# A change to a kernel

A Trainium2 kernel in Tile. Each change is traced through the code before it is run; then its result is given, and at the end why.

## The inputs

From the reference program:

~~~python
kernel_name = 'mk_xattn_seq_d2_seqx_r2_eb1a96'
~~~

The reference program's inputs, by name, type and shape:

~~~text
x: float32 [4, 1024, 1024]
ctx_2048: float32 [4, 64, 1024]
mask_Bx1xSxS2_ff0: float32 [4, 1, 1024, 64]
mask_BxS2_bf1: bool [4, 64]
L0_xattn_Wq: float32 [1024, 1024]
L0_xattn_bq: float32 [1024]
L0_xattn_Wk: float32 [1024, 256]
L0_xattn_bk: float32 [256]
L0_xattn_Wv: float32 [1024, 256]
L0_xattn_bv: float32 [256]
L0_xattn_Wo: float32 [1024, 1024]
L0_xattn_bo: float32 [1024]
L0_xattn_gamma: float32 [1024]
L0_xattn_beta: float32 [1024]
L1_xattn_Wq: float32 [1024, 1024]
L1_xattn_Wk: float32 [1024, 1024]
L1_xattn_Wv: float32 [1024, 1024]
L1_xattn_Wo: float32 [1024, 1024]
L1_xattn_ln_gamma: float32 [1024]
L1_xattn_ln_beta: float32 [1024]
L1_xattn_gate: float32 [1]
~~~

## The kernel

This version passes the check below.

~~~python
from contextlib import ExitStack
import concourse.bass as bass
import concourse.tile as tile
from concourse import mybir
from concourse.masks import make_identity
from concourse._compat import with_exitstack
F32 = mybir.dt.float32
U8 = mybir.dt.uint8
AF = mybir.ActivationFunctionType
ALU = mybir.AluOpType
AX = mybir.AxisListType
P = 128
H = 1024
KC = H // P
HK = KC // 2
HW = H // 2
B = 4
L = 1024
S = 64
NTOK = B * L
SUB = 8
TB = SUB * P
HT = TB // 2
NSUB = NTOK // P
NBLK = NTOK // TB
NPAIR = NSUB // 2
Q = 32
NQ = P // Q
QW = H // NQ
PPB = NPAIR // B
SCALE0 = 1.0 / 32.0**0.5
SCALE1 = 64.0**-0.5
EPS0 = 1e-6
EPS1 = 1e-5
MASKED = -3.0e38
LEAST_MAX = -1.0e38
@with_exitstack
def tile_two_cross_attentions(
    ctx: ExitStack,
    tc: tile.TileContext,
    x: bass.AP,
    cx: bass.AP,
    mask0: bass.AP,
    mask1: bass.AP,
    wq0: bass.AP,
    bq0: bass.AP,
    wk0: bass.AP,
    bk0: bass.AP,
    wv0: bass.AP,
    bv0: bass.AP,
    wo0: bass.AP,
    bo0: bass.AP,
    gamma0: bass.AP,
    beta0: bass.AP,
    wq1: bass.AP,
    wk1: bass.AP,
    wv1: bass.AP,
    wo1: bass.AP,
    gamma1: bass.AP,
    beta1: bass.AP,
    gate: bass.AP,
    y: bass.AP,
):
    nc = tc.nc
    def sub_ap(t):
        return slice(t * P, (t + 1) * P)
    const = ctx.enter_context(tc.tile_pool(name="const", bufs=1))
    dram = ctx.enter_context(tc.tile_pool(name="dram", bufs=1, space=bass.MemoryType.DRAM))
    wpool = ctx.enter_context(tc.tile_pool(name="weights", bufs=7))
    small = ctx.enter_context(tc.tile_pool(name="small", bufs=4))
    ps_wx = ctx.enter_context(tc.tile_pool(name="ps_wx", bufs=4, space=bass.MemoryType.PSUM))
    ps_one = ctx.enter_context(tc.tile_pool(name="ps_one", bufs=2, space=bass.MemoryType.PSUM))
    ps_big = ctx.enter_context(tc.tile_pool(name="ps_big", bufs=1, space=bass.MemoryType.PSUM))
    def big():
        return ps_big.tile([P, 1024], F32, tag="big", name="big")
    def one():
        return ps_one.tile([P, 512], F32, tag="one", name="one")
    def wx():
        return ps_wx.tile([P, 512], F32, tag="wx", name="wx")
    x1 = [dram.tile([2 * P, H], F32, tag=f"x1_{t}", name=f"x1_{t}") for t in range(NPAIR)]
    p1 = [dram.tile([2 * P, H], F32, tag=f"p1_{t}", name=f"p1_{t}") for t in range(NPAIR)]
    xTd = {t: dram.tile([P, KC, TB], F32, tag=f"xT_{t}", name=f"xTd_{t}") for t in range(2, NBLK)}
    oTd = [dram.tile([P, KC, 2 * P], F32, tag=f"oT_{t}", name=f"oTd_{t}") for t in range(NPAIR)]
    qTd = [dram.tile([P, KC, TB], F32, tag=f"qT_{t}", name=f"qTd_{t}") for t in range(NBLK)]
    v0d = dram.tile([B * S, 256], F32, tag="v0d", name="v0d")
    kTd = dram.tile([P, KC, B * S], F32, tag="kTd", name="kTd")
    vTd = dram.tile([P, KC, B * S], F32, tag="vTd", name="vTd")
    ad = dram.tile([B, H, H], F32, tag="ad", name="ad")
    bd = dram.tile([B, H, H], F32, tag="bd", name="bd")
    def open_pool(stack, name, bufs, side="left"):
        return stack.enter_context(tc.tile_pool(name=name, bufs=bufs, side=side, reuse_waits="tile"))
    def new_block(tag, name):
        return wpool.tile([P, HK, HW], F32, tag=tag, name=name)
    def block_of(w, i, j, tag, name, turned=False):
        t = new_block(tag, name)
        cols = slice(j * HW, (j + 1) * HW)
        if turned:
            rows = w.rearrange("(a k j) o -> a j k o", a=NQ, j=Q)
            for a in range(NQ):
                nc.sync.dma_start(
                    out=t[a * Q : (a + 1) * Q], in_=rows[a, :, i * HK : (i + 1) * HK, cols]
                )
        else:
            nc.sync.dma_start(
                out=t, in_=w[i * HW : (i + 1) * HW, cols].rearrange("(k p) o -> p k o", p=P)
            )
        return t
    def left_weight(w, tag, name):
        r = {"A11": block_of(w, 0, 0, tag, f"{name}_A11", True)}
        r["S2"] = new_block(tag, f"{name}_S2")
        r["S3"] = block_of(w, 0, 1, tag, f"{name}_A21", True)
        r["S1"] = new_block(tag, f"{name}_S1")
        r["S4"] = new_block(tag, f"{name}_S4")
        r["A22"] = block_of(w, 1, 1, tag, f"{name}_A22", True)
        r["A12"] = block_of(w, 1, 0, tag, f"{name}_A12", True)
        tt = nc.vector.tensor_tensor
        return r, [
            lambda: tt(r["S1"], r["S3"], r["A22"], ALU.add),
            lambda: tt(r["S3"], r["A11"], r["S3"], ALU.subtract),
            lambda: tt(r["S2"], r["S1"], r["A11"], ALU.subtract),
            lambda: tt(r["S4"], r["A12"], r["S2"], ALU.subtract),
        ]
    def right_sums(r):
        tt = nc.vector.tensor_tensor
        return [
            lambda: tt(r["T1"], r["T1"], r["B11"], ALU.subtract),
            lambda: tt(r["T2"], r["B22"], r["T1"], ALU.subtract),
            lambda: tt(r["T3"], r["T2"], r["B11"], ALU.subtract),
            lambda: tt(r["N4"], r["B21"], r["T2"], ALU.subtract),
        ]
    def right_weight(w, tag, name, turned=False):
        r = {"B11": block_of(w, 0, 0, tag, f"{name}_B11", turned)}
        r["T1"] = block_of(w, 0, 1, tag, f"{name}_B12", turned)
        r["B22"] = block_of(w, 1, 1, tag, f"{name}_B22", turned)
        r["B21"] = block_of(w, 1, 0, tag, f"{name}_B21", turned)
        for n in ("T3", "T2", "N4"):
            r[n] = new_block(tag, f"{name}_{n}")
        return r, right_sums(r)
    def run(steps):
        for s in steps:
            s()
    attention = ExitStack()
    kv0pool = open_pool(attention, "kv0", 1, "right")
    rows_cm = ExitStack()
    xpool = open_pool(rows_cm, "xrows", 4, "right")
    stpool = open_pool(rows_cm, "xturned", 2, "right")
    scratch_cm = ExitStack()
    scratch = open_pool(scratch_cm, "scratch", 1)
    cnat = []
    for i in range(2):
        t = scratch.tile([P, H], F32, tag="cnat", name=f"ctx_{i}", bufs=2)
        nc.sync.dma_start(out=t, in_=cx[i * P : (i + 1) * P, :])
        cnat.append(t)
    wkv0 = []
    for w, n in ((wk0, "wk0"), (wv0, "wv0")):
        t = wpool.tile([P, KC, 256], F32, tag="wb", name=n)
        nc.sync.dma_start(out=t, in_=w.rearrange("(k p) o -> p k o", p=P))
        wkv0.append(t)
    def constant(ap, shape, name, dt=F32, pool=const):
        t = pool.tile(shape, dt, tag=name, name=name)
        nc.sync.dma_start(out=t, in_=ap)
        return t
    bk_sb = constant(bk0, [P, 2], "bk")
    bv_sb = constant(bv0.partition_broadcast(P), [P, 256], "bv", F32, scratch)
    bq_sb = constant(bq0, [P, KC], "bq")
    gamma1_sb = constant(gamma1, [P, KC], "gamma1")
    beta1_sb = constant(beta1, [P, KC], "beta1")
    mask1_sb = constant(mask1.partition_broadcast(P), [P, B, S], "mask1", U8)
    gate_sb = constant(gate.partition_broadcast(P), [P, 1], "gate")
    w1k = {(i, j): block_of(wk1, i, j, "wb", f"wk1_{i}{j}") for j in range(2) for i in range(2)}
    w1v = {(i, j): block_of(wv1, i, j, "wb", f"wv1_{i}{j}") for j in range(2) for i in range(2)}
    w_q, w_q_sums = left_weight(wq0, "wa", "wq0")
    def load_quarters(t, rows, queue=nc.sync):
        v = rows.rearrange("(u i) (a w) -> a i u w", i=Q, a=NQ)
        for a in range(NQ):
            queue.dma_start(out=t[a * Q : (a + 1) * Q], in_=v[a])
    def pair_rows(blk, i):
        if blk is None:
            return None
        xq = xpool.tile([P, 2 * NQ, QW], F32, tag="x", name=f"xq{blk}_{i}")
        at = blk * TB + i * 2 * P
        load_quarters(xq, x[at : at + 2 * P, :])
        return xq
    later = [(blk, i) for blk in xTd for i in range(4)]
    order = [(0, i) for i in range(4)] + later + [(1, i) for i in range(4)] + [(None, 0)] * 3
    ahead = [pair_rows(*order.pop(0)) for _ in range(3)]
    def next_rows():
        ahead.append(pair_rows(*order.pop(0)))
        return ahead.pop(0)
    ident = const.tile([P, P], F32, tag="ident", name="ident")
    make_identity(nc, ident)
    key_bias = const.tile([P, B, S], F32, tag="kbias", name="key_bias")
    nc.vector.tensor_copy(key_bias, mask1_sb)
    nc.vector.tensor_scalar(key_bias, key_bias, 1.0, -MASKED, ALU.subtract, ALU.mult)
    def normalize_steps(t, eps, name, late=False):
        st = small.tile([P, 2, 6], F32, tag="st", name=f"st_{name}")
        mv = small.tile([P, 2], F32, tag="mv", name=f"mv_{name}")
        rstd = small.tile([P, 1], F32, tag="rstd", name=f"rstd_{name}")
        def stats(i):
            r = nc.vector.bn_stats(st[:, i, :], t[:, i * 512 : (i + 1) * 512])
            if late:
                tc.keep_in_program_order(r)
        def deviation():
            nc.vector.bn_aggr(mv, st.rearrange("p a b -> p (a b)"))
            nc.vector.tensor_scalar(rstd, mv[:, 1:2], eps, None, ALU.add)
            nc.scalar.activation(rstd, rstd, AF.Sqrt)
        def scale():
            nc.vector.reciprocal(rstd, rstd)
            nc.vector.tensor_scalar(t, t, mv[:, 0:1], rstd, ALU.subtract, ALU.mult)
        return [lambda: stats(0), lambda: stats(1), deviation, scale]
    def transpose_ctx(layer):
        ct = scratch.tile([P, KC, B * S], F32, tag="ct", name=f"ctxT{layer}", bufs=2)
        for k in range(KC):
            ps = one() if k % 2 else wx()
            for i in range(2):
                nc.tensor.transpose(ps[:, i * P : (i + 1) * P], cnat[i][:, sub_ap(k)], ident)
            if layer == 0 and k % 2:
                nc.scalar.copy(ct[:, k, :], ps[:, 0:256])
            elif layer == 0:
                nc.vector.tensor_copy(ct[:, k, :], ps[:, 0:256])
            else:
                nc.vector.tensor_scalar(
                    ct[:, k, :], ps[:, 0:256], gamma1_sb[:, k : k + 1], beta1_sb[:, k : k + 1],
                    ALU.mult, ALU.add,
                )
        return ct
    kv0 = kv0pool.tile([P, 2048], F32, tag="kv0", name="kv0")
    nc.gpsimd.memset(kv0, 0.0)
    k0bd = kv0[:, 0:1024].rearrange("p (b c n) -> p b c n", b=B, c=2)
    v0bd = kv0[:, 1024:2048].rearrange("p (b c i n) -> p b c i n", b=B, c=2, i=2)
    ct = transpose_ctx(0)
    for c in range(2):
        ps = one()
        for k in range(KC):
            nc.tensor.matmul(
                ps[:, 0:256], wkv0[0][:, k, sub_ap(c)], ct[:, k, :], start=(k == 0), stop=(k == KC - 1)
            )
        for j in range(4):
            q = slice(j * 32, (j + 1) * 32)
            nc.vector.tensor_scalar(
                k0bd[q, :, c, (j % 2) * S : (j % 2 + 1) * S], ps[q, 0:256].rearrange("p (b s) -> p b s", b=B),
                bk_sb[q, c : c + 1], None, ALU.add,
            )
    for i in range(2):
        run(normalize_steps(cnat[i], EPS1, f"ctx{i}", True))
    for bb in range(2):
        ps = one()
        for k in range(KC):
            nc.tensor.matmul(
                ps[:, 0:256], ct[:, k, sub_ap(bb)], wkv0[1][:, k, :],
                start=(k == 0), stop=(k == KC - 1),
            )
        v = scratch.tile([P, 256], F32, tag="v0", name=f"v0_{bb}", bufs=2)
        nc.vector.tensor_tensor(v, ps[:, 0:256], bv_sb, ALU.add)
        nc.sync.dma_start(out=v0d[sub_ap(bb), :], in_=v)
    for e in range(2):
        for i in range(2):
            j = 2 * i + e
            for c in range(2):
                at = c * P + j * 32
                nc.sync.dma_start(
                    out=v0bd[e * S : (e + 1) * S, :, c, i, e * 32 : (e + 1) * 32],
                    in_=v0d[:, at : at + 32].rearrange("(b s) d -> s b d", b=B),
                )
    ct = transpose_ctx(1)
    kv1 = []
    for w, dst, n in ((w1k, kTd, "k1"), (w1v, vTd, "v1")):
        kvT = stpool.tile([P, KC, B * S], F32, tag="st", name=n)
        for c in range(KC):
            ps = one() if c % 2 else wx()
            for k in range(KC):
                nc.tensor.matmul(
                    ps[:, 0:256], w[k // HK, c // HK][:, k % HK, sub_ap(c % HK)], ct[:, k, :],
                    start=(k == 0), stop=(k == KC - 1),
                )
            nc.scalar.copy(kvT[:, c, :], ps[:, 0:256])
        kv1.append((dst, kvT))
    tanh_gate = const.tile([P, 1], F32, tag="tanh", name="tanh_gate")
    nc.scalar.activation(tanh_gate, gate_sb, AF.Tanh)
    run(w_q_sums)
    def two():
        b = big()
        return [b[:, 0:512], b[:, 512:1024]]
    def turn(nat, dst, banks=None):
        for h in range(2):
            ps = banks[h] if banks else one()
            for k in range(HK):
                nc.tensor.transpose(ps[:, sub_ap(k)], nat[:, sub_ap(h * HK + k)], ident)
            nc.scalar.copy(dst(h), ps.rearrange("p (k l) -> p k l", k=HK))
    def turn_quarters(t, dst, ks):
        k0, k1 = ks
        nc.vector.transpose(
            dst.rearrange("p k (u i) -> p k u i", i=Q),
            t[:, :, k0 * Q : k1 * Q].rearrange("p u (k j) -> p k u j", j=Q),
        )
    def left_out(o, pool, name):
        a11, a21 = o[:, 0:HK, 0:P], o[:, 0:HK, P : 2 * P]
        a12, a22 = o[:, HK:KC, 0:P], o[:, HK:KC, P : 2 * P]
        s = {n: pool.tile([P, HK, P], F32, tag=n, name=f"{n}_{name}") for n in ("S1", "S2", "S4")}
        nc.vector.tensor_tensor(s["S1"], a21, a22, ALU.add)
        nc.vector.tensor_tensor(s["S2"], s["S1"], a11, ALU.subtract)
        nc.vector.tensor_tensor(a21, a11, a21, ALU.subtract)
        nc.vector.tensor_tensor(s["S4"], a12, s["S2"], ALU.subtract)
        return {"A11": a11, "A12": a12, "A22": a22, "S3": a21, **s}
    def project(a, w, r, fill, bias=None):
        fresh = set()
        def product(bank, s, m, first, last):
            for k in range(HK):
                nc.tensor.matmul(
                    bank, a[s][:, k, :], w[m][:, k, :],
                    start=first and k == 0, stop=last and k == HK - 1, skip_group_check=True,
                )
        def add(u, n, bank):
            at = r[u][:, n * 512 : (n + 1) * 512]
            if bias is None or (u, n) in fresh:
                nc.vector.tensor_tensor(at, bank, at, ALU.add)
            else:
                fresh.add((u, n))
                at = at.rearrange("p (h s) -> p h s", s=S)
                nc.vector.tensor_tensor(
                    at, bank.rearrange("p (h s) -> p h s", s=S),
                    bias.unsqueeze(1).to_broadcast([P, 512 // S, S]), ALU.add,
                )
        share = -(-len(fill) // 7)
        def others():
            for _ in range(min(share, len(fill))):
                fill.pop(0)()
        X, V = wx(), wx()
        product(X, "A11", "B11", True, False)
        add(0, 0, X)
        others()
        product(X, "S2", "T2", False, False)
        add(1, 0, X)
        others()
        product(V, "S3", "T3", True, False)
        add(1, 1, V)
        others()
        product(X, "S1", "T1", False, False)
        add(1, 1, X)
        others()
        product(X, "S4", "B22", False, True)
        add(0, 1, X)
        others()
        product(V, "A22", "N4", False, True)
        add(1, 0, V)
        others()
        W = wx()
        product(W, "A12", "B21", True, True)
        add(0, 0, W)
        others()
    def softmax_front(s, floor, name):
        mx = small.tile([P, 16], F32, tag="mx", name=f"mx_{name}")
        def largest():
            nc.vector.tensor_reduce(mx, s, AX.X, ALU.max)
            if floor:
                nc.vector.tensor_scalar(mx, mx, LEAST_MAX, None, ALU.max)
        def powers():
            nc.vector.tensor_tensor(s, s, mx.unsqueeze(2).to_broadcast([P, 16, S]), ALU.subtract)
            nc.scalar.activation(s, s, AF.Exp)
        return [largest, powers]
    def softmax_back(s, name, by_chunk=None):
        sm = small.tile([P, 16], F32, tag="sm", name=f"sm_{name}")
        def total():
            nc.vector.tensor_reduce(sm, s, AX.X, ALU.add)
            nc.vector.reciprocal(sm, sm)
        def divide():
            if by_chunk is None:
                nc.vector.tensor_tensor(s, s, sm.unsqueeze(2).to_broadcast([P, 16, S]), ALU.mult)
                return
            for a in range(NQ):
                h = slice(a * 4, (a + 1) * 4)
                nc.vector.tensor_tensor(
                    by_chunk.rearrange("p (c e a j) -> p a c e j", e=2, a=NQ, j=Q)[:, a],
                    s[:, h].rearrange("p c (e j) -> p c e j", e=2),
                    sm[:, h].unsqueeze(2).unsqueeze(3).to_broadcast([P, 4, 2, Q]),
                    ALU.mult,
                )
        return [total, divide]
    scratch_cm.close()
    queries_cm = ExitStack()
    etmp = open_pool(queries_cm, "etmp", 2)
    def rows0(blk):
        r = {
            n: new_block("wb", f"x{n}_{blk}") for n in ("B11", "B21", "T1", "B22", "T3", "T2", "N4")
        }
        taken = []
        def load(n):
            h, u = {"B11": (0, 0), "T1": (0, 1), "B22": (1, 1), "B21": (1, 0)}[n]
            nc.sync.dma_start(
                out=r[n], in_=xTd[blk][:, h * HK : (h + 1) * HK, u * HT : (u + 1) * HT]
            )
        def fill(n):
            h, u = {"B11": (0, 0), "T1": (0, 1), "B22": (1, 1), "B21": (1, 0)}[n]
            for i in range(2):
                if len(taken) <= 2 * u + i:
                    taken.append(next_rows())
                turn_quarters(
                    taken[2 * u + i], r[n][:, :, i * 2 * P : (i + 1) * 2 * P],
                    (h * HK, (h + 1) * HK),
                )
        f = load if blk in xTd else fill
        sums = right_sums(r)
        def b22():
            f("B22")
            run(sums[:3])
        def b21():
            f("B21")
            sums[3]()
        return r, {21: lambda: f("B11"), 24: lambda: f("T1"), 25: b22, 27: b21}
    def store_turned(blk, i):
        xq = next_rows()
        st = stpool.tile([P, KC, 2 * P], F32, tag="st", name=f"st{blk}_{i}")
        for h in range(2):
            turn_quarters(xq, st[:, h * HK : (h + 1) * HK, :], (h * HK, (h + 1) * HK))
        nc.sync.dma_start(out=xTd[blk][:, :, i * 2 * P : (i + 1) * 2 * P], in_=st)
    def query_steps(blk, rows):
        tmp = {}
        def product(bank, a, b, i, first, last):
            for k in range(HK):
                nc.tensor.matmul(
                    bank, w_q[a][:, k, sub_ap(i)], rows[b][:, k, :],
                    start=first and k == 0, stop=last and k == HK - 1, skip_group_check=True,
                )
        def keep(name, bank, i, h):
            t = tmp[name] = etmp.tile([P, HT], F32, tag=name, name=f"{name}_{blk}_{i}")
            m = h * HK + i
            nc.scalar.activation(t, bank, AF.Identity, bias=bq_sb[:, m : m + 1])
        def put(name, i, h, u):
            nc.sync.dma_start(out=qTd[blk][:, h * HK + i, u * HT : (u + 1) * HT], in_=tmp[name])
        def add(name, bank, i, h, u):
            nc.vector.tensor_tensor(tmp[name], bank, tmp[name], ALU.add)
            put(name, i, h, u)
        def p1(i):
            X = tmp["X"] = wx()
            product(X, "A11", "B11", i, True, False)
            keep("e", X, i, 0)
        def p2(i):
            W = wx()
            product(W, "A12", "B21", i, True, True)
            add("e", W, i, 0, 0)
        def p6(i):
            product(tmp["X"], "S2", "T2", i, False, False)
            keep("z", tmp["X"], i, 1)
        def p7(i):
            V = tmp["V"] = wx()
            product(V, "S3", "T3", i, True, False)
        def p5(i):
            product(tmp["X"], "S1", "T1", i, False, False)
            keep("u", tmp["X"], i, 1)
            add("u", tmp["V"], i, 1, 1)
        def p4(i):
            product(tmp["V"], "A22", "N4", i, False, True)
            add("z", tmp["V"], i, 1, 0)
        def p3(i):
            product(tmp["X"], "S4", "B22", i, False, True)
            keep("f", tmp["X"], i, 0)
            put("f", i, 0, 1)
        return [lambda i=i, p=p: p(i) for i in range(HK) for p in (p1, p6, p7, p5, p3, p4, p2)]
    probs = {}
    def attend0(t):
        b = t * P // L
        q = qpool.tile([P, KC, P], F32, tag="q", name=f"q0_{t}")
        nc.sync.dma_start(out=q, in_=qTd[t // SUB][:, :, sub_ap(t % SUB)])
        m = small.tile([P, S], F32, tag="m0", name=f"m0_{t}")
        nc.sync.dma_start(out=m, in_=mask0[sub_ap(t), :])
        def front(c):
            ps = big()
            for g in range(4):
                for i in range(2):
                    on, at = slice(i * 64, (i + 1) * 64), i * 512 + g * P
                    nc.tensor.matmul(
                        ps[:, at : at + P], q[on, c * 4 + g, :], k0bd[on, b, c, :],
                        start=True, stop=True,
                    )
            s = probs[t, c] = spool.tile([P, 16, S], F32, tag="s", name=f"s0_{t}_{c}")
            nc.vector.scalar_tensor_tensor(
                s, ps.rearrange("p (h s) -> p h s", h=16), SCALE0,
                m.unsqueeze(1).to_broadcast([P, 16, S]), ALU.mult, ALU.add,
            )
            run(softmax_front(s, False, f"0_{t}_{c}"))
        def back(c):
            run(softmax_back(probs[t, c], f"0_{t}_{c}"))
        return front, back
    def outputs0(t):
        b = t * P // L
        oT = opool.tile([P, KC, P], F32, tag="oT", name=f"oT0_{t}")
        pTs = {}
        def flip(c):
            p = probs.pop((t, c)).rearrange("p h s -> p (h s)")
            pT = pTs[c] = ppool.tile([P, 2, 512], F32, tag="pT", name=f"pT0_{t}_{c}")
            for i in range(2):
                ps = one()
                for g in range(4):
                    at = i * 512 + g * P
                    nc.tensor.transpose(ps[:, sub_ap(g)], p[:, at : at + P], ident)
                nc.scalar.copy(pT[:, i, :], ps)
        def values(c):
            ps = one()
            for i in range(2):
                nc.tensor.matmul(
                    ps[i * 64 : (i + 1) * 64, :], v0bd[:, b, c, i, :], pTs[c][:, i, :],
                    start=True, stop=True,
                )
            nc.scalar.copy(oT[:, c * 4 : (c + 1) * 4, :].rearrange("p g l -> p (g l)"), ps)
            if c == 1:
                nc.sync.dma_start(out=oTd[t // 2][:, :, sub_ap(t % 2)], in_=oT)
        return flip, values
    def mix(t, others):
        front, back = attend0(t)
        o = iter(others)
        def other():
            step = next(o, None)
            if step:
                step()
        front(0)
        other()
        front(1)
        back(0)
        other()
        if t:
            flip, values = outputs0(t - 1)
            flip(0)
        back(1)
        other()
        if t:
            flip(1)
        other()
        if t:
            values(0)
            values(1)
        for step in o:
            step()
    rows, fills = rows0(0)
    run(fills.values())
    steps = query_steps(0, rows)
    rows, fills = rows0(1)
    for n, step in enumerate(steps):
        step()
        if n % 5 in (0, 3) and later:
            store_turned(*later.pop(0))
        if n == 2:
            for dst, kvT in kv1:
                nc.sync.dma_start(out=dst, in_=kvT)
        if n in fills:
            fills[n]()
    rows_cm.close()
    qpool = open_pool(attention, "q0", 2, "right")
    spool = open_pool(attention, "scores", 4, "right")
    ppool = open_pool(attention, "probsT", 3, "right")
    opool = open_pool(attention, "outT", 2, "right")
    for blk in range(NBLK - 1):
        steps = query_steps(blk + 1, rows)
        if blk + 2 < NBLK:
            rows, fills = rows0(blk + 2)
            def both(n, fills=fills, steps=steps):
                steps[n]()
                if n in fills:
                    fills[n]()
            steps = [lambda n=n: both(n) for n in range(28)]
        for i in range(SUB):
            lo, hi = i * 7 // 2, (i + 1) * 7 // 2
            mix(blk * SUB + i, steps[lo:hi] if i < SUB - 1 else steps[lo:])
    queries_cm.close()
    fold_cm = ExitStack()
    fold = open_pool(fold_cm, "fold", 1)
    early_cm = ExitStack()
    early = open_pool(early_cm, "early", 1)
    def chunk(w, k, name):
        t = wpool.tile([P, H], F32, tag="wb", name=f"{name}_{k}")
        nc.sync.dma_start(out=t, in_=w[sub_ap(k), :])
        return t
    def folded_queries(kT, wch, k):
        wT = wpool.tile([P, KC, P], F32, tag="wb", name=f"wq1T_{k}")
        st = [wpool.tile([P, B, 512], F32, tag="wb", name=f"a_{k}_{n}") for n in range(2)]
        def first():
            turn(wch, lambda h: wT[:, h * HK : (h + 1) * HK, :])
        def heads(cc):
            banks = [wx(), wx()]
            for c2 in range(2):
                c = 2 * cc + c2
                for e in range(2):
                    q = slice(e * S, (e + 1) * S)
                    nc.tensor.matmul(
                        banks[e][:, c2 * 256 : (c2 + 1) * 256], wT[q, c, :], kT[q, c, :],
                        start=True, stop=True,
                    )
            at = st[cc // 2].rearrange("p b (c e s) -> p c e b s", e=2, s=S)
            for e in range(2):
                for c2 in range(2):
                    nc.scalar.activation(
                        at[:, (cc % 2) * 2 + c2, e],
                        banks[e][:, c2 * 256 : (c2 + 1) * 256].rearrange("p (b s) -> p b s", b=B),
                        AF.Copy, scale=SCALE1,
                    )
            if cc % 2:
                n = cc // 2
                nc.sync.dma_start(
                    out=ad[:, sub_ap(k), n * 512 : (n + 1) * 512].rearrange("b p o -> p b o"), in_=st[n]
                )
        return [first] + [lambda cc=cc: heads(cc) for cc in range(4)]
    def folded_values(vT, wch, c):
        def keys(bp):
            st = wpool.tile([P, 2, H], F32, tag="wb", name=f"b_{c}_{bp}")
            for n in range(2):
                banks = two() if n else [one(), one()]
                for e in range(2):
                    q = slice(e * S, (e + 1) * S)
                    nc.tensor.matmul(
                        banks[e], vT[q, c, sub_ap(bp)], wch[q, n * 512 : (n + 1) * 512],
                        start=True, stop=True,
                    )
                for e in range(2):
                    nc.scalar.activation(
                        st[:, e, n * 512 : (n + 1) * 512], banks[e], AF.Copy, scale=tanh_gate[:, 0:1]
                    )
            for b2 in range(2):
                nc.sync.dma_start(
                    out=bd[bp * 2 + b2, sub_ap(c), :].rearrange("(e s) o -> s e o", e=2),
                    in_=st[b2 * S : (b2 + 1) * S],
                )
        return [lambda bp=bp: keys(bp) for bp in range(2)]
    def load_outputs(pair):
        o = (o2pool if pair else early).tile([P, KC, 2 * P], F32, tag="o2", name=f"o2_{pair}")
        nc.sync.dma_start(out=o, in_=oTd[pair])
        r = []
        for u in range(2):
            t = pair * 2 + u
            ru = (rpool.tile([P, H], F32, tag="r", name=f"r_{t}") if pair
                  else early.tile([P, H], F32, tag="r", name=f"r_{t}", bufs=2))
            nc.sync.dma_start(out=ru, in_=x[sub_ap(t), :])
            nc.gpsimd.tensor_tensor(ru, ru, bo_sb, ALU.add)
            r.append(ru)
        return o, r
    kT = fold.tile([P, KC, B * S], F32, tag="kvT", name="kT")
    nc.sync.dma_start(out=kT, in_=kTd)
    wch = chunk(wq1, 0, "wq1")
    w_o, w_o_sums = right_weight(wo0, "wa", "wo0")
    bo_sb = constant(bo0.partition_broadcast(P), [P, H], "bo", F32, fold)
    for i in range(SUB):
        ahead = chunk(wq1, i + 1, "wq1") if i + 1 < KC else None
        mix((NBLK - 1) * SUB + i, folded_queries(kT, wch, i))
        wch = ahead
        if i == 3:
            run(w_o_sums)
        if i == 5:
            first_outputs = load_outputs(0)
    flip, values = outputs0(NSUB - 1)
    for part in (flip, values):
        for c in range(2):
            part(c)
    attention.close()
    last_cm = ExitStack()
    inner = ExitStack()
    lpool = open_pool(inner, "left", 1, "right")
    o2pool = open_pool(inner, "o2", 2, "right")
    stage = ExitStack()
    rpool = open_pool(stage, "res", 6, "right")
    c2 = open_pool(stage, "const2", 1, "right")
    gamma0_sb, beta0_sb = (
        constant(ap.partition_broadcast(P), [P, H], n, F32, c2)
        for ap, n in ((gamma0, "gamma0"), (beta0, "beta0"))
    )
    vT = fold.tile([P, KC, B * S], F32, tag="kvT", name="vT")
    nc.sync.dma_start(out=vT, in_=vTd)
    def close_rows(pair, r):
        def last(u):
            t = pair * 2 + u
            nc.gpsimd.tensor_tensor(r[u], r[u], gamma0_sb, ALU.mult)
            nc.gpsimd.tensor_tensor(r[u], r[u], beta0_sb, ALU.add)
            nc.sync.dma_start(out=x1[pair][sub_ap(u), :], in_=r[u])
        steps = []
        for u in range(2):
            steps += normalize_steps(r[u], EPS0, f"0_{pair * 2 + u}") + [lambda u=u: last(u)]
        return steps
    lefts = {}
    def load_x1(pair):
        xq = xqpool.tile([P, 2 * NQ, QW], F32, tag="xq", name=f"xq1_{pair}")
        load_quarters(xq, x1[pair])
        return xq
    def turn_x1(pair, xq, pool=None, tag="xT"):
        xT = (pool or xTpool).tile([P, KC, 2 * P], F32, tag=tag, name=f"xT_{pair}")
        def half(h):
            turn_quarters(xq, xT[:, h * HK : (h + 1) * HK, :], (h * HK, (h + 1) * HK))
        def blocks():
            lefts[pair] = left_out(xT, lpool if pool else lxpool, f"x_{pair}")
        return [lambda: half(0), lambda: half(1), blocks]
    fill = []
    ahead = first_outputs
    wch = chunk(wo1, 0, "wo1")
    for pair in range(NPAIR):
        o, r = ahead
        a = left_out(o, lpool, f"0_{pair}")
        if pair + 1 < NPAIR:
            ahead = load_outputs(pair + 1)
        if pair < KC:
            ahead_w = chunk(wo1, pair + 1, "wo1") if pair + 1 < KC else None
            fill += folded_values(vT, wch, pair)
            wch = ahead_w
        if pair == KC + 1:
            w_a, w_a_sums = right_weight(ad[0], "wb", "a0", True)
        if pair in (NPAIR - 3, NPAIR - 2):
            fill += w_a_sums[0:2] if pair == NPAIR - 3 else w_a_sums[2:4]
        if pair == 2:
            early_cm.close()
            xTpool = open_pool(last_cm, "x1T", 1)
            lxpool = open_pool(last_cm, "leftx", 1)
            xqpool = open_pool(last_cm, "x1q", 1)
        if pair == NPAIR - 4:
            xq = load_x1(1)
        if pair == NPAIR - 3:
            fill += turn_x1(1, xq)
        project(a, w_o, r, fill)
        fill = close_rows(pair, r)
        if pair == NPAIR - 2:
            xq = load_x1(0)
            turned = turn_x1(0, xq, o2pool, "o2")
            fill += turned[:2]
    w_b, w_b_sums = right_weight(bd[0], "wa", "b0", True)
    turned[2]()
    xq = load_x1(2)
    run(fill)
    stage.close()
    spool = open_pool(last_cm, "scores1", 4)
    pqpool = open_pool(last_cm, "p1q", 1)
    scores = {}
    def score(pair, fill):
        if pair:
            s = [spool.tile([P, H], F32, tag="s", name=f"s1_{pair}_{u}") for u in range(2)]
        else:
            both = o2pool.tile([P, 2, H], F32, tag="o2", name="s1_0")
            s = [both[:, u] for u in range(2)]
        project(lefts.pop(pair), w_a, s, fill, key_bias[:, pair // PPB, :])
        scores[pair] = [su.rearrange("p (h s) -> p h s", s=S) for su in s]
    def softmax1(pair):
        s = scores[pair]
        steps = []
        if pair in (0, NPAIR - 1):
            at_once[pair] = pqpool.tile([P, 2, H], F32, tag="pq", name=f"pn_{pair}")
        for u in range(2):
            steps += softmax_front(s[u], True, f"1_{pair}_{u}")
        for u in range(2):
            total, divide = softmax_back(
                s[u], f"1_{pair}_{u}", at_once[pair][:, u] if pair in at_once else None
            )
            def end(u=u, total=total, divide=divide):
                total()
                divide()
                if pair not in at_once:
                    nc.scalar.dma_start(
                        out=p1[pair][sub_ap(u), :], in_=s[u].rearrange("p h s -> p (h s)")
                    )
            steps.append(end)
        return steps
    def new_pT(pair):
        return ppool.tile([P, KC, 2 * P], F32, tag="pT", name=f"pT1_{pair}")
    def turn_at_once(pair):
        pT = new_pT(pair)
        del scores[pair]
        for u in range(2):
            turn(
                at_once[pair][:, u], lambda h: pT[:, h * HK : (h + 1) * HK, sub_ap(u)],
                two() if u else None,
            )
        return left_out(pT, lppool, f"p_{pair}")
    probs1 = {}
    at_once = {}
    def turn_p(pair):
        scores.pop(pair)
        pq = pqpool.tile([P, 2 * NQ, QW], F32, tag="pq", name=f"pq_{pair}")
        load_quarters(pq, p1[pair], nc.scalar)
        pT = new_pT(pair)
        def half(h):
            turn_quarters(pq, pT[:, h * HK : (h + 1) * HK, :], (h * HK, (h + 1) * HK))
        def blocks():
            probs1[pair] = left_out(pT, lppool, f"p_{pair}")
        return [lambda: half(0), lambda: half(1), blocks]
    score(0, [])
    score(1, softmax1(0) + w_b_sums)
    inner.close()
    ppool = open_pool(last_cm, "probsT1", 1, "right")
    lppool = open_pool(last_cm, "leftp", 1, "right")
    rpool = open_pool(last_cm, "res1", 4, "right")
    probs1[0] = turn_at_once(0)
    for pair in range(NPAIR):
        r = []
        for u in range(2):
            ru = rpool.tile([P, H], F32, tag="r", name=f"r1_{pair}_{u}")
            nc.sync.dma_start(out=ru, in_=x1[pair][sub_ap(u), :])
            r.append(ru)
        fill = []
        if pair + 2 < NPAIR:
            fill += turn_x1(pair + 2, xq)
        if pair + 1 < NPAIR:
            fill += softmax1(pair + 1)
        if (pair + 2) % PPB == 0 and pair + 2 < NPAIR:
            b = (pair + 2) // PPB
            w_a, w_a_sums = right_weight(ad[b], "wb", f"a{b}", True)
            fill += w_a_sums
        project(probs1.pop(pair), w_b, r, fill)
        if (pair + 1) % PPB == 0 and pair + 1 < NPAIR:
            b = (pair + 1) // PPB
            w_b, w_b_sums = right_weight(bd[b], "wa", f"b{b}", True)
        else:
            w_b_sums = []
        for u in range(2):
            nc.sync.dma_start(out=y[(pair * 2 + u) * P : (pair * 2 + u + 1) * P, :], in_=r[u])
        if pair + 3 < NPAIR:
            xq = load_x1(pair + 3)
        if pair + 2 < NPAIR:
            score(pair + 2, w_b_sums[:3] + turn_p(pair + 1) + w_b_sums[3:])
        elif pair + 1 < NPAIR:
            probs1[pair + 1] = turn_at_once(pair + 1)
    last_cm.close()
    fold_cm.close()
def kernel(**inputs):
    import numpy as np
    import concourse.bacc as bacc
    from concourse.bass_utils import run_bass_kernel_spmd
    given = {k: np.asarray(v) for k, v in inputs.items()}
    def heads0(a, axis):
        shape = a.shape
        a = a.reshape(*shape[:axis], 2, 4, 4, 32, *shape[axis + 1 :])
        return np.swapaxes(a, axis + 1, axis + 2).reshape(shape)
    def columns(a):
        return a.reshape(-1, P).T
    ins = {
        "x": given["x"].reshape(NTOK, H),
        "ctx": given["ctx_2048"].reshape(B * S, H),
        "mask0": given["mask_Bx1xSxS2_ff0"].reshape(NTOK, S),
        "mask1": given["mask_BxS2_bf1"],
        "wq0": heads0(given["L0_xattn_Wq"], 1),
        "bq0": columns(heads0(given["L0_xattn_bq"], 0)),
        "wk0": given["L0_xattn_Wk"],
        "bk0": columns(given["L0_xattn_bk"]),
        "wv0": given["L0_xattn_Wv"],
        "bv0": given["L0_xattn_bv"],
        "wo0": heads0(given["L0_xattn_Wo"], 0),
        "bo0": given["L0_xattn_bo"],
        "gamma0": given["L0_xattn_gamma"],
        "beta0": given["L0_xattn_beta"],
        "wq1": given["L1_xattn_Wq"].T,
        "wk1": given["L1_xattn_Wk"].T,
        "wv1": given["L1_xattn_Wv"].T,
        "wo1": given["L1_xattn_Wo"].T,
        "gamma1": columns(given["L1_xattn_ln_gamma"]),
        "beta1": columns(given["L1_xattn_ln_beta"]),
        "gate": given["L1_xattn_gate"],
    }
    nc = bacc.Bacc("TRN2", target_bir_lowering=False, num_devices=1)
    arrays, args = {}, []
    for name, a in ins.items():
        a = np.ascontiguousarray(a)
        arrays[f"in_{name}_dram"] = a
        args.append(
            nc.dram_tensor(f"in_{name}_dram", a.shape, mybir.dt.from_np(a.dtype), kind="ExternalInput").ap()
        )
    args.append(nc.dram_tensor("out_dram", (NTOK, H), F32, kind="ExternalOutput").ap())
    with tile.TileContext(nc) as tc:
        tile_two_cross_attentions(tc, *args)
    r = run_bass_kernel_spmd(nc, [arrays], core_ids=[0])
    return r.results[0]["out_dram"].reshape(B, L, H)
~~~

## The check

Each version is built for the chip and then run in the instruction-level simulator with its race detector on. The run must end, and the outputs must be finite and agree with the reference within bounds. A version can fail by a data race, a semaphore race, a deadlock, NaN or inf, wrong values, a read of memory that it has not written, or a refusal by the build. The simulator fills memory that was never written with NaN and refuses most reads of bytes that still belong to an earlier tile. Tile gives a tile its slot at its first write; tiles of one tag take their slots in the order in which the code first writes them, while other ready work may be reordered; a deadlock over slots is found when the kernel is built. The race detector takes semaphore waits and drains, with what follows from them, as order. Queue order serves between TensorE's matmuls and transposes, except in the row-tile case below; on another engine it does not order a compute instruction's write after an earlier compute instruction's read, whatever the distance. It also counts as data races, when nothing orders them, two engines on one PSUM bank and 32-partition quadrant, reads included; two matmuls from different row tiles of one tiling mode into one bank and quadrant; and two Pool instructions in which different Q7 cores both read or both write the same 16 partitions, the cores being counted from each operand's start partition. A wait on an engine's compute instruction covers its earlier compute instructions. Most reads of SBUF or PSUM bytes last written under another tensor's name are refused, padding included.

## Change 1, to the kernel above

~~~diff
--- before.py
+++ after.py
@@ -302,7 +302,7 @@
         nc.vector.tensor_tensor(a21, a11, a21, ALU.subtract)
         nc.vector.tensor_tensor(s["S4"], a12, s["S2"], ALU.subtract)
         return {"A11": a11, "A12": a12, "A22": a22, "S3": a21, **s}
-    def project(a, w, r, fill, bias=None):
+    def project(a, w, r, fill, bias=None, tail=None):
         fresh = set()
         def product(bank, s, m, first, last):
             for k in range(HK):
@@ -341,6 +341,8 @@
         product(X, "S4", "B22", False, True)
         add(0, 1, X)
         others()
+        if tail:
+            tail()
         product(V, "A22", "N4", False, True)
         add(1, 0, V)
         others()
@@ -412,7 +414,7 @@
         st = stpool.tile([P, KC, 2 * P], F32, tag="st", name=f"st{blk}_{i}")
         for h in range(2):
             turn_quarters(xq, st[:, h * HK : (h + 1) * HK, :], (h * HK, (h + 1) * HK))
-        nc.sync.dma_start(out=xTd[blk][:, :, i * 2 * P : (i + 1) * 2 * P], in_=st)
+        nc.scalar.dma_start(out=xTd[blk][:, :, i * 2 * P : (i + 1) * 2 * P], in_=st)
     def query_steps(blk, rows):
         tmp = {}
         def product(bank, a, b, i, first, last):
@@ -685,13 +687,13 @@
             lefts[pair] = left_out(xT, lpool if pool else lxpool, f"x_{pair}")
         return [lambda: half(0), lambda: half(1), blocks]
     fill = []
-    ahead = first_outputs
+    ahead_o, ahead_r = first_outputs
+    ahead_a = left_out(ahead_o, lpool, "0_0")
     wch = chunk(wo1, 0, "wo1")
     for pair in range(NPAIR):
-        o, r = ahead
-        a = left_out(o, lpool, f"0_{pair}")
+        r, a = ahead_r, ahead_a
         if pair + 1 < NPAIR:
-            ahead = load_outputs(pair + 1)
+            ahead_o, ahead_r = load_outputs(pair + 1)
         if pair < KC:
             ahead_w = chunk(wo1, pair + 1, "wo1") if pair + 1 < KC else None
             fill += folded_values(vT, wch, pair)
@@ -709,14 +711,19 @@
             xq = load_x1(1)
         if pair == NPAIR - 3:
             fill += turn_x1(1, xq)
-        project(a, w_o, r, fill)
+        def tail():
+            nonlocal ahead_a
+            if pair + 1 < NPAIR:
+                ahead_a = left_out(ahead_o, lpool, f"0_{pair + 1}")
+            else:
+                turned[2]()
+        project(a, w_o, r, fill, tail=tail)
         fill = close_rows(pair, r)
         if pair == NPAIR - 2:
             xq = load_x1(0)
             turned = turn_x1(0, xq, o2pool, "o2")
             fill += turned[:2]
     w_b, w_b_sums = right_weight(bd[0], "wa", "b0", True)
-    turned[2]()
     xq = load_x1(2)
     run(fill)
     stage.close()
~~~

### Trace

1. The hunks, in order.
 - `project` gains `tail=None`.
 - `if tail: tail()` is placed after the fifth `others()`, that is after `product(X, "S4", "B22", ...)` and before `product(V, "A22", "N4", ...)`.
 - `store_turned` moves its store to `xTd` from `nc.sync` to `nc.scalar`.
 - `ahead` is split into `ahead_o, ahead_r`, and `left_out(ahead_o, lpool, "0_0")` runs before the loop (pool `left`, bufs 1, tags S1, S2, S4).
 - In the loop, `r, a = ahead_r, ahead_a`, and `load_outputs` fills the split names.
 - `tail` is defined per pair. It calls `left_out` for pair+1, or `turned[2]()` on the last pair.
 - `turned[2]()` after the loop is removed.

2. `tail` default: `score` and the layer-1 `project` calls pass no tail. For those calls `if tail:` is false and the emitted instructions are unchanged.

3. `store_turned` on the scalar queue. `xTd[blk][:, :, i*256:(i+1)*256]` is a plain fp32 copy from SBUF to DRAM. The Trainium skill's DMA page puts plain DMAs from ACT on HWDGE just as from SP, so it is legal. The reader is `load(n)` on `nc.sync` through the same tile `xTd[blk]`. Could the load pass the store? Both name one pool tile, so the dependency is tracked and a semaphore wait is emitted whatever the queue. The `st` slot (bufs 2) is likewise released on the store's completion. Closed.

4. `left_out` before the loop. `first_outputs` was made at i == 5 of the last mix loop: `o` is `early` tag o2, loaded from `oTd[0]`. `lpool` is opened before this line, and S1_0_0, S2_0_0, S4_0_0 take their first slots. The in-place write to a21 follows the read of a21 in S1's add on the same tile, which is tracked. Closed.

5. Slots of `lpool` for pairs 0 to 14. Does the tail write S1 of pair+1 while pair still needs S1? Inside `project` the order is A11, S2, S3, S1, S4, then tail, then A22, A12. S1, S2 and S4 of the pair are all consumed by matmuls written before the tail. The two products left read `a["A22"]` and `a["A12"]`, which are slices of `o` and not of `lpool`. The new S1 waits on the release after the S1 product, S2 after the S2 product, and S4 after the S4 product, so no cycle forms. First trip: the tail at pair 0 makes pair 1's set from `ahead_o` loaded at the top of pair 0. Middle trip: pair 7 makes pair 8's. Closed.

6. Slots of `o2pool` (bufs 2). At pair 7, o7 and o8 are held. o9 is loaded at the top of pair 8 and takes o7's slot after the A12 product of pair 7. `left_out` of o8 in the pair 7 tail only touches o8. `early_cm.close()` at pair 2 comes after pair 0's last use of its `o`, and of its `r` in `close_rows(0)`, whose steps ran as fill in `project` of pair 1. Closed.

7. Python names. `nonlocal ahead_a` binds to a local of the enclosing kernel function, assigned before the loop. `pair` is read when `tail` is called inside the same iteration, so its value is current. `next_rows` uses the name `ahead`, but its last call is before this part. Closed.

8. The last trip, pair = 15 (NPAIR = 32 // 2 = 16). The tail calls `turned[2]()`, which is `blocks`, that is `left_out(xT, lpool, "x_0")`. Question: are `turned[0]` and `turned[1]`, the only writers of xT_0, emitted before it? They were appended at pair 14: `fill = close_rows(pair, r)` and then `fill += turned[:2]`.
 - `normalize_steps` returns 4 closures: stats 0, stats 1, deviation, scale. `close_rows` adds one `last` per u, so it has 2 × 5 = 10 steps.
 - With the two halves, `fill` has 12 entries. At pair 15 nothing else is added: `pair < KC` is false, `pair in (13, 14)` is false, and `pair == 13` is false.

9. Counting consumption: `share = -(-len(fill) // 7)` = ceil(12/7) = 2. `others()` pops 2 each time. After A11: 2. After S2: 4. After S3: 6. After S1: 8. After S4: 10. Those ten are exactly `close_rows(14)`. The tail runs now, with `[turned[0], turned[1]]` still in `fill`. The sixth `others()`, after the A22 product, pops them.

10. Consequence. `xT = o2pool.tile([P, KC, 2 * P], F32, tag="o2", name="xT_0")` has no write at this point. `blocks` first emits `tensor_tensor(s["S1"], a21, a22, ALU.add)`, with a21 = `xT[:, 0:4, 128:256]` and a22 = `xT[:, 4:8, 128:256]`. Could scheduling put the halves first? Dependencies come from program order of accesses, so the later `nc.vector.transpose` writes are ordered after these reads rather than before. No earlier write gives the tile its data. The o2 slot it could take previously held o14, which is another tile's data. In the old code `turned[2]()` stood after the loop, when all 12 steps had been popped (7 × 2 ≥ 12).

11. What else follows: `a21 = a11 - a21` would then be overwritten by the transposes, so S3 would hold raw values as well, and `score(0)` would use wrong blocks. That comes later than the read itself.

12. Remaining place: `lefts[0]` takes the `lpool` slots after pair 15's S4 product, as in step 5, so no deadlock arises there. `xq` is still the load of `x1[0]` until `load_x1(2)`, and the halves captured it as an argument. Closed.

13. Weighing: the queue move and the early `left_out` for pairs 0 to 14 close. The tail at pair 15 reads xT_0 before either half is written, on every schedule, because the count 5 × 2 = 10 < 12 is fixed at build time. The forecast is a read of a tile with no written data. A builder refusal of the same read is a lesser possibility, and wrong values would follow only if the read were let through.

Verdict before the run: it reads memory that it has not written, or goes out of bounds (chance of passing: 3 in 100).

### Result

The version read memory that it had not written, or went out of bounds.

~~~text
RuntimeError: Attempt to read data for sbuf tensor xT_0_5959 (id: 783) accessed memory that's potentially conflicting with
  - o2_14_5782 (line 625, id: 754)
~~~

## Trying a fix

Steps 9 and 10 found it: `xT_0_5959` (id 783) is read by the pair 15 tail while its slot still counts as `o2_14_5782` (id 754). The two halves stand eleventh and twelfth in `fill`. They must come among the first ten; placing them first keeps the tail where it is.

~~~diff
--- before.py
+++ after.py
@@ -723,5 +723,5 @@
             xq = load_x1(0)
             turned = turn_x1(0, xq, o2pool, "o2")
-            fill += turned[:2]
+            fill = turned[:2] + fill
     w_b, w_b_sums = right_weight(bd[0], "wa", "b0", True)
     xq = load_x1(2)
~~~

Twelve steps still give a share of 2, so the first `others()` of pair 15 emits both halves and the tail follows four calls later. The ten closing steps of pair 14 keep their order and end by the sixth call. The new risk is an earlier claim on the o2 slot, but o14's last matmul was written in pair 14. The `x1[0]` load precedes the halves, so a slot cycle is unlikely. Chance of passing: 88 in 100.

The patched version passed the check.

The pass confirms that emitting both halves before the tail gives the read its data; no chip ran the patched version. The patch cures the fault. It gives up the old place of `close_rows(14)`'s steps, now written behind the halves. "They must come among the first ten" is too strong: the tail could also run what is left in `fill` just before `turned[2]()`. No run tested the queue move or early `left_out` alone.

## Why change 1 failed

The deciding rule is that program order in the code fixes which access depends on which: a read written before its tile's first write waits for no data, and the check refuses most reads of bytes that still belong to an earlier tile. Before the change, `turned[2]()` stood after the loop, when the seven `others()` of pair 15 had run both halves.

By the code a chip would be harmed too (not run): `score(0)` would use wrong operands.

The trace in hindsight. The forecast was right, and steps 8 to 10 decided it, with the count of pops before the tail. The message bears out step 10 on the slot's earlier owner. Step 8 is wrong to call the two halves the only writers of `xT_0`: `left_out` also writes a21 in place. That write comes after its first read of a21 and a22, so the forecast stands.

The patched version keeps the scalar-queue store and the early `left_out`, and passed with both.

To carry over. When a consumer moves from after a loop into the middle of a call that drains a work list, count the pops before the new point against the positions of its producers in the list.
